# A change to a kernel

A Trainium2 kernel in raw Bass. Each change is traced through the code before it is run; then its result is given, and at the end why.

## The inputs

From the reference program:

~~~python
kernel_name = 'mk_vit_tower_cls_d1_tok_img512_r4_7e84dc'
~~~

The reference program's inputs, by name, type and shape:

~~~text
x: float32 [16, 96, 96, 3]
cls_tok: float32 [1, 1, 128]
L0_tok_conv_w: float32 [16, 16, 15, 128]
L0_tok_conv_b: float32 [128]
L0_tok_gamma: float32 [128]
L0_tok_beta: float32 [128]
L0_tok_dense_w: float32 [128, 128]
L0_tok_dense_b: float32 [128]
L0_attn_Wqkv: float32 [384, 128]
L0_attn_gamma: float32 [384]
L0_attn_beta: float32 [384]
L0_attn_Wproj: float32 [128, 128]
L0_attn_bproj: float32 [128]
L0_ffn_router_w: float32 [128, 8]
L0_ffn_w1: float32 [8, 128, 512]
L0_ffn_b1: float32 [8, 512]
L0_ffn_w2: float32 [8, 512, 128]
L0_ffn_b2: float32 [8, 128]
L0_ffn_gamma: float32 [8, 128]
L0_ffn_beta: float32 [8, 128]
~~~

## The kernel

This version passes the check below. Parts that the changes do not touch are left out, as marked.

~~~python
from contextlib import ExitStack
import numpy as np
import concourse.bass as bass
from concourse import mybir
F32 = mybir.dt.float32
BF16 = mybir.dt.bfloat16
F32R = mybir.dt.float32r
ALU = mybir.AluOpType
ACT = mybir.ActivationFunctionType
AX = mybir.AxisListType
B, IMG, CH, PATCH, D = 16, 96, 3, 16, 128
SIDE = IMG // PATCH
NP = SIDE * SIDE
NT = NP + 1
TOK = B * NT
PTOK = B * NP
TILES = -(-TOK // 128)
PAD = TILES * 128
HEADS, HD = 8, 16
E, F = 8, 512
FT = F // 128
BANK = 512
CUTS = ((0, BANK), (BANK, TOK))
PCUTS = ((0, BANK), (BANK, PTOK))
XROW = (IMG + 2) * CH
RNE = float(2 ** 23)
TIE = float(2 ** -22)
CAP = 4.0
V_B1, V_B2, V_CONVB, V_TG, V_TB, V_DENSEB, V_AG, V_AB, V_BPROJ, V_CLS, NV = 0, 32, 40, 41, 42, 43, 44, 47, 50, 51, 52
C_ID, C_CENTRE, C_NOT_LAST, C_NOT_FIRST, C_EVEN, C_ODD, C_RANK, C_TOP, C_BOTTOM, C_EPS, C_KEEP, CN = \
    0, 128, 256, 257, 258, 259, 260, 268, 269, 270, 273, 275
EPS = (1e-3, 1e-5, 1e-6)
# ... lines 33 to 49 left out
    def __init__(self, eng, sem):
        self.eng, self.sem, self.n = eng, sem, 0
    def mark(self, ins):
        self.n += 1
        ins.then_inc(self.sem, 1)
    def wait(self):
        self.eng.wait_ge(self.sem, self.n)
    def then(self, ins):
        self.mark(ins)
        self.wait()
def vit_layer(nc, consts, x, cls_tok, conv_w, conv_b, tok_g, tok_b, dense_w, dense_b, wqkv, attn_g, attn_b,
              wproj, bproj, router_w, w1, b1, w2, b2, ffn_g, ffn_b, out):
    with ExitStack() as ctx:
        def sb(name, shape, dt=F32):
            return ctx.enter_context(nc.sbuf_tensor(name, shape, dt))
        def sem(name):
            return ctx.enter_context(nc.semaphore(name))
        cst = sb("cst", [128, CN])
        ident = cst[:, C_ID:C_ID + 128]
        centre = cst[:, C_CENTRE:C_CENTRE + 128]
        evens = cst[:, C_KEEP:C_KEEP + 2]
        identb = sb("identb", [128, 128], BF16)
        ones = sb("ones", [128, 1])
        twos = sb("twos", [128, 128])
        vec = sb("vec", [64, 128])
        vecT = sb("vecT", [128, NV])
        vecC = sb("vecC", [128, NV])
        dw = sb("dw", [128, D])
        dwg = sb("dwg", [128, 2, D])
        c0 = sb("c0", [128, 2])
# ... lines 80 to 90 left out
        H = sb("H", [128, B, NT])
        Hc = sb("Hc", [128, B, NT])
        wt = sb("wt", [128, 4, D])
        wtT = sb("wtT", [128, 5, D])
# ... lines 95 to 105 left out
        A = sb("A", [128, 4, B // 2, 2 * NT], BF16)
# ... lines 107 to 109 left out
        rw = sb("rw", [128, E])
        L = sb("L", [128, TILES, E])
# ... lines 112 to 126 left out
        with ExitStack() as scope:
            def room(name, shape, dt=F32):
                return scope.enter_context(nc.sbuf_tensor(name, shape, dt))
# ... lines 130 to 132 left out
            XT = room("XT", [128, 8, PTOK])
# ... lines 134 to 145 left out
        with ExitStack() as scope:
            pre = scope.enter_context(nc.sbuf_tensor("pre", [128, 3, TOK], F32))
            pre2 = scope.enter_context(nc.sbuf_tensor("pre2", [128, 3, TOK], F32))
            spk = scope.enter_context(nc.sbuf_tensor("spk", [128, TOK], F32))
            spk2 = scope.enter_context(nc.sbuf_tensor("spk2", [128, TOK], F32))
            av0 = scope.enter_context(nc.sbuf_tensor("av0", [128, 4, 4, NT], F32))
            av = scope.enter_context(nc.sbuf_tensor("av", [128, B, NT], F32))
        hs = sb("hs", [128, 2, FT, TOK], F32R)
        X3p = sb("X3p", [128, 2, TOK], F32R)
        PS = ctx.enter_context(nc.psum_tensor("PS", [128, 8, BANK], F32))
        def wide(bank, cols):
            return PS[:, bank:bank + 2, :].rearrange("p b n -> p (b n)")[:, 0:cols]
        def halves(bank):
            return PS[:, bank:bank + 2, 0:TOK // 2]
        def in_halves(row):
            return row.rearrange("p (h n) -> p h n", h=2)
        def tile5(bank, t, rows=128):
            return PS[0:rows, bank + t // 4, (t % 4) * 128:(t % 4) * 128 + 128]
        s_cst, s_x, s_vec = sem("s_cst"), [sem("s_x0"), sem("s_x1")], sem("s_vec")
        s_halo_rows = sem("s_halo_rows")
        s_w = [sem(f"s_shift{i}") for i in range(5)]
        s_whalo, s_wt, s_dw, s_rw, s_w1, s_w2, s_gb = (sem(n) for n in
                                                      ("s_whalo", "s_wt", "s_dw", "s_rw", "s_w1", "s_w2", "s_gb"))
        pads = sem("pads")
        wpads = sem("wpads")
        tails = sem("tails")
        halo_ok = sem("halo_ok")
        px_act, px_dve = sem("px_act"), sem("px_dve")
        xt_ps, xt_act, xt_dve = sem("xt_ps"), sem("xt_act"), sem("xt_dve")
        small_ps, small_sb = sem("small_ps"), sem("small_sb")
        wk_ok, conv_ps, y_ok, sq_ok = sem("wk_ok"), sem("conv_ps"), sem("y_ok"), sem("sq_ok")
        dense_ok = sem("dense_ok")
# ... lines 178 to 195 left out
        dve_own, pool_own, act_own = sem("dve_own"), sem("pool_own"), sem("act_own")
        def gather(copy, k):
            m, c = k // 3, k % 3
            pix = xin[:, 1 + 8 * m:9 + 8 * m, CH:CH + IMG * CH].rearrange("p r (j w c) -> p j r w c", w=PATCH, c=CH)
            return copy(own_px[:, k, :, :].rearrange("p j (r w) -> p j r w", w=PATCH), pix[:, :, :, :, c])
        block = ctx.enter_context(nc.Block())
        @block.sync
        def _(sp):
            bands = x.rearrange("b (i r) w c -> (b i) r (w c)", r=PATCH)
            for m in range(2):
                nc.sync.dma_start(xin[:, 1 + 8 * m:9 + 8 * m, CH:CH + IMG * CH],
                                  bands[:, 8 * m:8 * m + 8, :]).then_inc(s_x[m], 16)
            nc.sync.dma_start(cst[:, :], consts).then_inc(s_cst, 16)
            sp.wait_ge(pads, 2)
            nc.sync.dma_start(xin[1:96, 0, CH:CH + IMG * CH], bands[0:95, PATCH - 1, :]).then_inc(s_halo_rows, 16)
            nc.sync.dma_start(xin[0:95, PATCH + 1, CH:CH + IMG * CH], bands[1:96, 0, :]).then_inc(s_halo_rows, 16)
            wq = conv_w.rearrange("i j c d -> (i j) (c d)")
            sp.wait_ge(wpads, 4)
            for s, step in ((0, 0), (1, 1), (2, -1), (3, PATCH), (4, -PATCH)):
                cols = slice(3 * s * D, (3 * s + 3) * D)
                if step == 0:
                    nc.sync.dma_start(wsh[:, 0, :, :], wq[:, cols].rearrange("(m q) n -> q m n", m=2)).then_inc(s_w[s], 16)
                    continue
                for m in range(2):
                    lo, hi = max(0, 128 * m + step), min(256, 128 * m + 128 + step)
                    nc.sync.dma_start(wsh[lo - step - 128 * m:hi - step - 128 * m, s, m, :],
                                      wq[lo:hi, cols]).then_inc(s_w[s], 16)
            nc.sync.dma_start(wt[:, 0:3, :], wqkv.rearrange("(k p) c -> p k c", p=128)).then_inc(s_wt, 16)
            nc.sync.dma_start(wt[:, 3, :], wproj).then_inc(s_wt, 16)
            nc.sync.dma_start(dw[:, :], dense_w).then_inc(s_dw, 16)
            nc.sync.dma_start(rw[:, :], router_w).then_inc(s_rw, 16)
            sides = (conv_w[:, 0, 3:6, :], conv_w[:, PATCH - 1, 6:9, :], conv_w[0, :, 9:12, :], conv_w[PATCH - 1, :, 12:15, :])
            for s, w in enumerate(sides):
                nc.sync.dma_start(wk[16 * s:16 * s + 16, 6:8, :], w[:, 0:3:2, :]).then_inc(s_whalo, 16)
                nc.sync.dma_start(wk[64 + 16 * s:80 + 16 * s, 6, :], w[:, 1, :]).then_inc(s_whalo, 16)
            nc.sync.dma_start(gbc[:, :, :].rearrange("p e d -> p (e d)"),
                              ffn_g.rearrange("e d -> (e d)").partition_broadcast(128)).then_inc(s_gb, 16)
            nc.sync.dma_start(fb[:, :], ffn_b).then_inc(s_gb, 16)
            for half in range(2):
                if half:
                    sp.wait_ge(w1_low, E // 2)
                    sp.wait_ge(w2_cen, E // 2)
                else:
                    sp.wait_ge(xt_ps, 16)
                four = slice(half * E // 2, (half + 1) * E // 2)
                nc.sync.dma_start(raw[:, 1, :, :].rearrange("p e (f d) -> p e f d", d=D),
                                  w2[four].rearrange("e (f p) d -> p e f d", p=128)).then_inc(s_w2, 16)
                nc.sync.dma_start(raw[:, 0, :, :], w1[four].rearrange("e p f -> p e f")).then_inc(s_w1, 16)
            def fill(e, slot):
                one = e if isinstance(e, int) else bass.ds(e, 1)
                src = parts[:, e, :, :] if isinstance(e, int) else parts[:, bass.ds(e, 1), :, :].rearrange("p o k f -> p (o k) f")
                nc.sync.dma_start(slot_w[:, slot, 0:2, :].bitcast(F32), src[:, 0:2, :].bitcast(F32)).then_inc(w1_slot[slot], 16)
                nc.sync.dma_start(slot_w[:, slot, 2:4, :].bitcast(F32), src[:, 2:4, :].bitcast(F32)).then_inc(w2_slot[slot], 16)
                nc.sync.dma_start(b1s[:, slot, :], vecT[:, bass.ds(e * FT + V_B1, FT)]).then_inc(b1_slot[slot], 16)
# ... lines 250 to 264 left out
            for t in range(TILES):
                sp.wait_ge(out_ok, t + 1)
                n = min(128, TOK - 128 * t)
                nc.sync.dma_start(rows[128 * t:128 * t + n, :], acc[0:n, t, :]).then_inc(s_out, 16)
            sp.wait_ge(s_out, 16 * TILES)
        @block.gpsimd
        def _(pool):
            for row, v in ((V_B1, b1.rearrange("e (f p) -> (e f) p", p=128)), (V_B2, b2),
                           (V_CONVB, conv_b.rearrange("(a d) -> a d", a=1)), (V_TG, tok_g.rearrange("(a d) -> a d", a=1)),
                           (V_TB, tok_b.rearrange("(a d) -> a d", a=1)), (V_DENSEB, dense_b.rearrange("(a d) -> a d", a=1)),
                           (V_AG, attn_g.rearrange("(k d) -> k d", d=D)), (V_AB, attn_b.rearrange("(k d) -> k d", d=D)),
                           (V_BPROJ, bproj.rearrange("(a d) -> a d", a=1)), (V_CLS, cls_tok.rearrange("a b d -> (a b) d"))):
                nc.gpsimd.dma_start(vec[row:row + v.shape[0], :], v).then_inc(s_vec, 16)
            xw = xin[:, :, :].rearrange("p r (w c) -> p r w c", c=CH)
            pool.wait_ge(pads, 3)
            pool.wait_ge(s_cst, 16)
            pool.wait_ge(s_x[0], 16)
            pool.wait_ge(s_x[1], 16)
# ... lines 283 to 289 left out
            for side, row, mask in ((2, 0, C_TOP), (3, PATCH + 1, C_BOTTOM)):
                for c in range(CH):
                    nc.gpsimd.tensor_scalar(
                        halo[:, :, c, side, :],
                        xw[:, row, 1:IMG + 1, c].rearrange("p (j w) -> p j w", w=PATCH),
                        cst[0:96, mask:mask + 1], None, ALU.mult).then_inc(halo_ok, 1)
            pool.wait_ge(small_sb, 2)
            pool.wait_ge(tails, 8)
            nc.gpsimd.tensor_scalar(H[:, :, 0], sq[:, 0:B], 0.0, vecT[:, V_CLS:V_CLS + 1], ALU.mult, ALU.add).then_inc(h_ok, 1)
            nc.gpsimd.tensor_scalar(Hc[:, :, 0], sq[:, 0:B], 0.0, vecC[:, V_CLS:V_CLS + 1], ALU.mult, ALU.add).then_inc(h_ok, 1)
            left = wtT[:, :, :]
            for part in range(2):
# ... lines 302 to 321 left out
            def low(e, f, begin=False):
                pool.wait_ge(hi_ok, e * FT + (f + 1))
                if not begin:
                    pool.wait_ge(mm2_done, e * FT + (f + 1 - FT))
                nc.gpsimd.tensor_tensor(hs[:, 1, f, :], rel[:, f % 2, :], hs[:, 0, f, :].bitcast(F32),
                                        ALU.subtract).then_inc(lo_pool, 1)
            def add(e):
                pool.wait_ge(z_ok, e + 2)
                gamma = gbc[:, e:e + 1, :] if isinstance(e, int) else gbc[:, bass.ds(e, 1), :]
                nc.gpsimd.tensor_tensor(zg[:, :, :], z[:, :, :], gamma.to_broadcast([128, TILES, D]), ALU.mult).then_inc(zg_ok, 1)
                pool.wait_ge(zg_ok, e + 1)
                pool.wait_ge(acc_ok, e + 1)
                nc.gpsimd.tensor_tensor(acc[:, :, :], acc[:, :, :], zg[:, :, :], ALU.add).then_inc(acc_ok, 1)
            def window(e, begin=False, end=False):
                low(e, 3, begin)
                if not begin:
                    add(e - 1)
                if not end:
                    low(e + 1, 1)
# ... lines 341 to 347 left out
        @block.tensor
        def _(pe):
            pe.wait_ge(s_cst, 16)
            pe.wait_ge(s_vec, 160)
            nc.tensor.transpose(PS[:, 4, 0:NV], vec[0:NV, :], ident[0:NV, 0:NV]).then_inc(small_ps, 1)
            def turn(k, half):
                n = 2 * k + half
                if n >= 4:
                    pe.wait_ge(xt_act if half == 0 else xt_dve, n // 2 - 1)
                for j in range(3):
                    pj = 3 * half + j
                    if k < 6:
                        pix, rows = own_px[:, k, pj, :], 128
                    elif k == 6:
                        pix, rows = halo[:, pj, 0:2, :, :].rearrange("p c s i -> p (c s i)"), 128
                    else:
                        pix, rows = halo[:, pj, 2, :, :].rearrange("p s i -> p (s i)"), 64
                    mm = nc.tensor.transpose(PS[0:rows, n % 4, 96 * j:96 * j + 96], pix, ident[0:96, 0:96])
                mm.then_inc(xt_ps, 1)
            for k in range(6):
                pe.wait_ge(px_act if k % 3 == 0 else px_dve, 1 + k // 3 if k % 3 == 0 else k - k // 3)
                for half in range(2):
                    turn(k, half)
            pe.wait_ge(small_sb, 1)
            nc.tensor.matmul(PS[:, 4, 128:128 + NV], centre, vecT[:, :], start=True, stop=True).then_inc(small_ps, 1)
            pe.wait_ge(halo_ok, 12)
            for k in (6, 7):
                for half in range(2):
                    turn(k, half)
            for k in range(8):
                if k == 2:
                    pe.wait_ge(s_wt, 32)
                    for v in range(4):
                        mm = nc.tensor.transpose(PS[:, 5, 128 * v:128 * v + 128], wt[:, v, :], ident)
                    mm.then_inc(small_ps, 1)
                    pe.wait_ge(s_dw, 16)
                    pe.wait_ge(small_sb, 2)
                    nc.tensor.matmul(PS[:, 4, 200:201], dw[:, :], vecT[:, V_TB:V_TB + 1], start=True, stop=True).then_inc(small_ps, 1)
                    pe.wait_ge(small_sb, 4)
                    nc.tensor.matmul(PS[:, 4, 202:203], centre, c0[:, 0:1], start=True, stop=True).then_inc(small_ps, 1)
                pe.wait_ge(wk_ok, k + 1)
                pe.wait_ge(xt_act, k + 1)
                pe.wait_ge(xt_dve, k + 1)
                rows = 128 if k < 7 else 64
                for n, (a, b) in enumerate(PCUTS):
                    mm = nc.tensor.matmul(PS[:, 6 + n, 0:b - a], wkc[0:rows, k, :], XT[0:rows, k, a:b],
                                          start=(k == 0), stop=(k == 7))
            mm.then_inc(conv_ps, 1)
            def squares(n, bank):
                pe.wait_ge(sq_ok, n)
                for t in range(TILES):
                    mm = nc.tensor.matmul(PS[:, bank, t:t + 1], sq[:, 128 * t:128 * t + 128], ones[:, :], start=True, stop=True)
                mm.then_inc(var_ps, 1)
            def spread(n, bank):
                for t in range(TILES):
                    pe.wait_ge(diag_ok, TILES * (n - 1) + t + 1)
                    mm = nc.tensor.matmul(tile5(bank, t), twos[:, :], diag[:, t, :], start=True, stop=True)
                mm.then_inc(bc_ps, 1)
# ... lines 406 to 408 left out
                for n, (a, b) in enumerate(PCUTS):
                    mm = nc.tensor.matmul(PS[:, 2 * v + n, 0:b - a], dwg[:, v, :], ysb[:, a:b], start=True, stop=True)
                mm.then_inc(t_ps, 1)
            squares(1, 6)
            pe.wait_ge(small_sb, 5)
            spread(1, 4)
            squares(2, 6)
# ... lines 416 to 424 left out
            def scores(rnd, banks):
                for p in range(4):
                    pr = 4 * rnd + p
                    for half in range(2):
                        col = NT * (2 * pr + half)
                        for hp in range(4):
                            mm = nc.tensor.matmul(
                                PS[64 * half:64 * half + 64, banks[hp], 2 * NT * p:2 * NT * p + 2 * NT],
                                kvs[32 * hp:32 * hp + 32, 0, col:col + 64], qe[32 * hp:32 * hp + 32, :, col:col + NT],
                                start=True, stop=True)
                mm.then_inc(sc_ps, 1)
# ... lines 436 to 480 left out
            def exact(bank, w, x, start, stop):
                for k, (i, j) in enumerate(((0, 0), (0, 1), (1, 0))):
                    for n in range(2):
                        mm = nc.tensor.matmul(PS[:, bank + n, 0:TOK // 2], w[i], x[j][:, n * TOK // 2:(n + 1) * TOK // 2],
                                              start=start and k == 0, stop=stop and k == 2)
                return mm
            def first(slot, f):
                exact(2 * (f % 2), [slot_w[:, slot, k, 128 * f:128 * f + 128] for k in (0, 1)],
                      [X3p[:, k, :] for k in (0, 1)], True, True).then_inc(g_ps, 1)
            def second(slot, f):
                exact(4, [slot_w[:, slot, k, 128 * f:128 * f + 128] for k in (2, 3)],
                      [hs[:, k, f, :] for k in (0, 1)], f == 0, f == FT - 1).then_inc(mm2_done, 1)
            def turn_back():
                for t in range(TILES):
                    mm = nc.tensor.transpose(tile5(6, t), ysum[:, 128 * t:128 * t + 128], ident)
                mm.then_inc(turn_ps, 1)
# ... lines 497 to 540 left out
            mm.then_inc(beta_ps, 1)
        @block.scalar
        def _(act):
            for m in range(2):
                act.wait_ge(s_x[m], 16)
                gather(nc.scalar.copy, 3 * m).then_inc(px_act, 1)
            act.wait_ge(small_ps, 1)
            nc.scalar.copy(vecT[:, :], PS[:, 4, 0:NV]).then_inc(small_sb, 1)
            def evacuate(k):
                rows = 128 if k < 7 else 64
                act.wait_ge(xt_ps, 2 * k + 1)
                nc.scalar.copy(
                    XT[0:rows, k, :].rearrange("p (q j) -> p j q", j=SIDE)[:, 0:3, :],
                    PS[0:rows, 2 * k % 4, 0:288].rearrange("p (j q) -> p j q", j=3)).then_inc(xt_act, 1)
            for k in range(6):
                evacuate(k)
            act.wait_ge(small_ps, 2)
            nc.scalar.copy(vecC[:, :], PS[:, 4, 128:128 + NV]).then_inc(small_sb, 1)
            evacuate(6)
            evacuate(7)
            act.wait_ge(small_ps, 3)
            nc.scalar.copy(wtT[:, 0:4, :], PS[:, 5, :].rearrange("p (k c) -> p k c", k=4)).then_inc(small_sb, 1)
            act.wait_ge(small_ps, 4)
            nc.scalar.activation(c0[:, 0:1], PS[:, 4, 200:201], ACT.Identity,
                                 bias=vecT[:, V_DENSEB:V_DENSEB + 1]).then_inc(small_sb, 1)
            act.wait_ge(small_ps, 5)
            nc.scalar.copy(c0[:, 1:2], PS[:, 4, 202:203]).then_inc(small_sb, 1)
            act.wait_ge(wcen_ok, 1)
            nc.scalar.copy(wpart[:, 0, :, :], wtT[:, :, :]).then_inc(wpart_ok, 1)
            for part in (1, 2):
                act.wait_ge(wrem_ok, part)
                nc.scalar.copy(wpart[:, part, :, :], wrem[:, part - 1, :, :]).then_inc(wpart_ok, 1)
            def high(e):
                at = e % (E // 2)
                act.wait_ge(s_w1, 16 * (e // 4 + 1))
                act.wait_ge(conv_ps, 1)
                nc.scalar.copy(parts[:, e, 0, :], raw[:, 0, at, :]).then_inc(w1_high, 1)
                act.wait_ge(w2_cen, e + 1)
                nc.scalar.copy(parts[:, e, 2, :], cen[:, e % 2, :]).then_inc(w2_high, 1)
# ... lines 580 to 584 left out
            def root(n):
                act.wait_ge(v_ok, n)
                nc.scalar.activation(r_s[:, :], r_v[:, :], ACT.Sqrt).then_inc(root_ok, 1)
            act.wait_ge(t_ps, 1)
            nc.scalar.copy(h0[:, 0, :], wide(0, PTOK)).then_inc(t_sb, 1)
            root(1)
            act.wait_ge(t_ps, 2)
            nc.scalar.copy(h0[:, 1, :], wide(2, PTOK)).then_inc(t_sb, 1)
            act.wait_ge(h0_ok, 1)
            nc.scalar.activation(Hc[:, :, 1:NT], h1[:, :].rearrange("p (b n) -> p b n", b=B), ACT.Identity,
                                 bias=c0[:, 1:2]).then_inc(h_ok, 1)
            act.wait_ge(h_ok, 3)
            nc.scalar.activation(sq[:, 0:TOK], Hc[:, :, :].rearrange("p b n -> p (b n)"), ACT.Square).then_inc(sq_ok, 1)
# ... lines 598 to 622 left out
            def relu(e, slot, f, pair, begin=False):
                act.wait_ge(g_ps, e * FT + (f + 1))
                if f == 0:
                    act.wait_ge(b1_slot[slot], pair * 16 + 16)
                if not begin:
                    act.wait_ge(hi_ok, e * FT + (f - 1))
                    act.wait_ge(lo_pool if f % 2 else lo_dve, e * 2 + f // 2)
                nc.scalar.activation(in_halves(rel[:, f % 2, :]), halves(2 * (f % 2)), ACT.Relu, bias=b1s[:, slot, f:f + 1]).then_inc(relu_ok, 1)
            def statistics(e):
                act.wait_ge(turn_ps, e + 1)
                for t in range(TILES):
                    nc.scalar.activation(junk[:, t, :], tile5(6, t), ACT.Square,
                                         accum_out=ssq[:, t:t + 1]).then_inc(ssq_ok, 1)
                act.wait_ge(ssq_ok, e * TILES + TILES)
                nc.scalar.activation(f_s[:, 0, :], ssq[:, :], ACT.Sqrt, scale=1.0 / D,
                                     bias=cst[:, C_EPS + 2:C_EPS + 3]).then_inc(froot, 1)
            def scale(e):
                act.wait_ge(ffac, e + 1)
                act.wait_ge(acc_ok, e + 1)
                for t in range(TILES):
                    zt = nc.scalar.activation(z[:, t, :], tile5(6, t), ACT.Copy, scale=frw[:, t:t + 1])
                zt.then_inc(z_ok, 1)
            def window(pair, slot, begin=False, end=False):
                e = pair * 2 + slot
                relu(e, slot, 2, pair)
                if not begin:
                    statistics(e - 1)
                relu(e, slot, 3, pair)
                if not end:
                    relu(e + 1, 1 - slot, 0, pair + slot)
                if not begin:
                    scale(e - 1)
                if not end:
                    relu(e + 1, 1 - slot, 1, pair + slot)
# ... lines 657 to 672 left out
        def _(dve):
            own = Steps(dve, dve_own)
            for row in (0, PATCH + 1):
                nc.vector.memset(xin[:, row, :], 0.0).then_inc(pads, 1)
            nc.vector.memset(xin[:, 1:PATCH + 1, :].rearrange("p r (w c) -> p r w c", c=CH)[:, :, 0:IMG + 2:IMG + 1, :],
                             0.0).then_inc(pads, 1)
            for s, rows, m in ((1, slice(96, 128), 1), (2, slice(0, 32), 0), (3, slice(96, 128), 1), (4, slice(0, 32), 0)):
                nc.vector.memset(wsh[rows, s, m, :], 0.0).then_inc(wpads, 1)
            for tile_, val in ((ones[:, :], 1.0), (twos[:, :], 2.0), (sq[:, :], 1.0), (kvs[:, :, TOK:PAD], 0.0),
                               (X3[:, TOK:PAD], 0.0), (ysum[:, TOK:PAD], 0.0), (acc[:, TILES - 1, :], 0.0)):
                nc.vector.memset(tile_, val).then_inc(tails, 1)
            dve.wait_ge(s_cst, 16)
            nc.vector.tensor_copy(identb[:, :], ident).then_inc(tails, 1)
            for m in range(2):
                dve.wait_ge(s_x[m], 16)
                for c in (1, 2):
                    gather(nc.vector.tensor_copy, 3 * m + c).then_inc(px_dve, 1)
            def evacuate(k):
                rows = 128 if k < 7 else 64
                dve.wait_ge(xt_ps, 2 * k + 2)
                nc.vector.tensor_copy(
                    XT[0:rows, k, :].rearrange("p (q j) -> p j q", j=SIDE)[:, 3:6, :],
                    PS[0:rows, (2 * k + 1) % 4, 0:288].rearrange("p (j q) -> p j q", j=3)).then_inc(xt_dve, 1)
            for k in range(6):
                evacuate(k)
            flat = [wk[:, 3 * m:3 * m + 3, :].rearrange("p c d -> p (c d)") for m in range(2)]
            dve.wait_ge(s_w[0], 16)
            for s in range(1, 5):
                dve.wait_ge(s_w[s], 32)
                for m in range(2):
                    before = wsh[:, 0, m, :] if s == 1 else flat[m]
                    if s > 1:
                        dve.wait_ge(dve_own, own.n - 1)
                    if s < 3:
                        mask = cst[:, C_NOT_LAST:C_NOT_LAST + 1] if s == 1 else cst[:, C_NOT_FIRST:C_NOT_FIRST + 1]
                        own.mark(nc.vector.scalar_tensor_tensor(flat[m], wsh[:, s, m, :], mask, before, ALU.mult, ALU.add))
                    else:
                        own.mark(nc.vector.tensor_tensor(flat[m], wsh[:, s, m, :], before, ALU.add))
            for lo, hi, rows in ((0, 3, 128), (3, 6, 128), (6, 7, 128), (7, 8, 64)):
                if lo == 6:
                    dve.wait_ge(s_whalo, 128)
                own.wait()
                own.then(nc.vector.tensor_reduce(mean8[0:rows, lo:hi], wk[0:rows, lo:hi, :], AX.X, ALU.add))
                own.then(nc.vector.tensor_scalar(nmean8[0:rows, lo:hi], mean8[0:rows, lo:hi], 1.0 / D, None, ALU.mult))
                nc.vector.tensor_tensor(wkc[0:rows, lo:hi, :], wk[0:rows, lo:hi, :],
                                        nmean8[0:rows, lo:hi].unsqueeze(2).to_broadcast([rows, hi - lo, D]),
                                        ALU.subtract).then_inc(wk_ok, hi - lo)
                if hi == 6:
                    for k in (6, 7):
                        evacuate(k)
            dve.wait_ge(s_dw, 16)
            dve.wait_ge(small_sb, 1)
            own.then(nc.vector.tensor_scalar(dwg[:, 0, :], dw[:, :], vecT[:, V_TG:V_TG + 1], None, ALU.mult))
            own.then(nc.vector.tensor_reduce(mean8[:, 0:1], dwg[:, 0, :], AX.X, ALU.add))
            own.then(nc.vector.tensor_scalar(nmean8[:, 0:1], mean8[:, 0:1], 1.0 / D, None, ALU.mult))
            nc.vector.tensor_scalar(dwg[:, 1, :], dwg[:, 0, :], nmean8[:, 0:1], None, ALU.subtract).then_inc(dense_ok, 2)
            dve.wait_ge(small_sb, 3)
            own.then(nc.vector.tensor_reduce(mean8[:, 1:2], wtT[:, 3, :], AX.X, ALU.add))
            own.then(nc.vector.tensor_scalar(nmean8[:, 1:2], mean8[:, 1:2], 1.0 / D, None, ALU.mult))
            nc.vector.tensor_scalar(wtT[:, 4, :], wtT[:, 3, :], nmean8[:, 1:2], None, ALU.subtract).then_inc(wcen_ok, 1)
            def row_means(e):
                dve.wait_ge(s_w2, 16 * (e // 4 + 1))
                own.then(nc.vector.tensor_reduce(w2s[:, e, :], raw[:, 1, e % (E // 2), :].rearrange("p (f d) -> p f d", d=D),
                                                 AX.X, ALU.add))
                nc.vector.tensor_scalar(w2m[:, e, :], w2s[:, e, :], 1.0 / D, None, ALU.mult).then_inc(w2m_ok, 1)
            for e in range(E // 2):
                row_means(e)
            def factor(n, bank):
                dve.wait_ge(var_ps, n)
                nc.vector.tensor_scalar(r_v[:, :], PS[:, bank, 0:TILES], 1.0 / D, EPS[n - 1], ALU.mult, ALU.add).then_inc(v_ok, 1)
                dve.wait_ge(root_ok, n)
                own.then(nc.vector.reciprocal(r_a[:, :], r_s[:, :]))
                own.then(nc.vector.tensor_tensor(r_b[:, :], r_v[:, :], r_a[:, :], ALU.mult))
                own.then(nc.vector.tensor_tensor(r_c[:, :], r_b[:, :], r_s[:, :], ALU.add))
                own.then(nc.vector.reciprocal(r_h[:, :], r_c[:, :]))
                for t in range(TILES):
                    nc.vector.tensor_scalar(diag[:, t, :], ident, r_h[:, t:t + 1], None, ALU.mult).then_inc(diag_ok, 1)
# ... lines 750 to 823 left out
            def bc(col):
                return col.unsqueeze(2).to_broadcast([128, TILES, E])
# ... lines 826 to 829 left out
            def best(level, values, top, pick):
                own.then(nc.vector.tensor_reduce(top, values, AX.X, ALU.max))
                own.then(nc.vector.tensor_tensor(g[0][:, :, :], values, bc(top), ALU.is_equal))
                own.then(nc.vector.tensor_tensor(g[1][:, :, :], g[0][:, :, :], rank, ALU.mult))
                own.then(nc.vector.tensor_reduce(gs[:, 5, :], g[1][:, :, :], AX.X, ALU.max))
                own.then(nc.vector.tensor_tensor(pick, g[1][:, :, :], bc(gs[:, 5, :]), ALU.is_equal))
# ... lines 836 to 839 left out
            def close_sum(e):
                dve.wait_ge(mm2_done, e * FT + FT)
                if not (isinstance(e, int) and e == 0):
                    dve.wait_ge(turn_ps, e)
                bias = vecC[:, V_B2 + e:V_B2 + e + 1] if isinstance(e, int) else vecC[:, bass.ds(e + V_B2, 1)]
                nc.vector.scalar_tensor_tensor(in_halves(ysum[:, 0:TOK]), halves(4), bias, in_halves(X3[:, 0:TOK]), ALU.add,
                                               ALU.add).then_inc(ysum_ok, 1)
            def split(e, f, begin=False):
                dve.wait_ge(relu_ok, e * FT + (f + 1))
                if not begin:
                    dve.wait_ge(mm2_done, e * FT + (f + 1 - FT))
                nc.vector.tensor_copy(hs[:, 0, f, :], rel[:, f % 2, :]).then_inc(hi_ok, 1)
                if f % 2 == 0:
                    dve.wait_ge(hi_ok, e * FT + (f + 1))
                    nc.vector.tensor_tensor(hs[:, 1, f, :], rel[:, f % 2, :], hs[:, 0, f, :].bitcast(F32),
                                            ALU.subtract).then_inc(lo_dve, 1)
# ... lines 856 to 871 left out
            def window(e, end=False):
                close_sum(e - 1)
                split(e, 2)
                split(e, 3)
                finish(e - 1)
                if not end:
                    split(e + 1, 0)
                    split(e + 1, 1)
# ... lines 880 to 911 left out
_INS = ['x', 'cls_tok', 'L0_tok_conv_w', 'L0_tok_conv_b', 'L0_tok_gamma', 'L0_tok_beta', 'L0_tok_dense_w',
        'L0_tok_dense_b', 'L0_attn_Wqkv', 'L0_attn_gamma', 'L0_attn_beta', 'L0_attn_Wproj', 'L0_attn_bproj',
        'L0_ffn_router_w', 'L0_ffn_w1', 'L0_ffn_b1', 'L0_ffn_w2', 'L0_ffn_b2', 'L0_ffn_gamma', 'L0_ffn_beta']
def kernel(**inputs):
    import concourse.bacc as _bacc
    from concourse.bass_utils import run_bass_kernel_spmd as _run
    nc = _bacc.Bacc("TRN2", target_bir_lowering=False, num_devices=1)
    arrays = {"consts_dram": constants()}
    for name in _INS:
        arrays[f"in_{name}_dram"] = np.ascontiguousarray(inputs[name])
    args = [nc.dram_tensor(n, a.shape, F32, kind="ExternalInput").ap() for n, a in arrays.items()]
    out = nc.dram_tensor("out_dram", (B, NT, D), F32, kind="ExternalOutput").ap()
    vit_layer(nc, *args, out)
    r = _run(nc, [arrays], core_ids=[0])
    return r.results[0]["out_dram"]
~~~

## The check

Each version is built for the chip and then run in the instruction-level simulator with its race detector on. The run must end, and the outputs must be finite and agree with the reference within bounds. A version can fail by a data race, a semaphore race, a deadlock, NaN or inf, wrong values, a read of memory that it has not written, or a refusal by the build. The simulator fills memory that was never written with NaN and refuses most reads of bytes that still belong to an earlier tile.

## Change 1, to the kernel above

~~~diff
--- before.py
+++ after.py
@@ -163,7 +163,7 @@
             return PS[0:rows, bank + t // 4, (t % 4) * 128:(t % 4) * 128 + 128]
         s_cst, s_x, s_vec = sem("s_cst"), [sem("s_x0"), sem("s_x1")], sem("s_vec")
         s_halo_rows = sem("s_halo_rows")
-        s_w = [sem(f"s_shift{i}") for i in range(5)]
+        s_w = [[sem(f"s_shift{i}_half{m}") for i in range(5)] for m in range(2)]
         s_whalo, s_wt, s_dw, s_rw, s_w1, s_w2, s_gb = (sem(n) for n in
                                                       ("s_whalo", "s_wt", "s_dw", "s_rw", "s_w1", "s_w2", "s_gb"))
         pads = sem("pads")
@@ -171,7 +171,7 @@
         tails = sem("tails")
         halo_ok = sem("halo_ok")
         px_act, px_dve = sem("px_act"), sem("px_dve")
-        xt_ps, xt_act, xt_dve = sem("xt_ps"), sem("xt_act"), sem("xt_dve")
+        xt_ps, xt_sb = sem("xt_ps"), sem("xt_sb")
         small_ps, small_sb = sem("small_ps"), sem("small_sb")
         wk_ok, conv_ps, y_ok, sq_ok = sem("wk_ok"), sem("conv_ps"), sem("y_ok"), sem("sq_ok")
         dense_ok = sem("dense_ok")
@@ -205,29 +205,32 @@
             for m in range(2):
                 nc.sync.dma_start(xin[:, 1 + 8 * m:9 + 8 * m, CH:CH + IMG * CH],
                                   bands[:, 8 * m:8 * m + 8, :]).then_inc(s_x[m], 16)
-            nc.sync.dma_start(cst[:, :], consts).then_inc(s_cst, 16)
+                if m == 0:
+                    nc.sync.dma_start(cst[:, :], consts).then_inc(s_cst, 16)
             sp.wait_ge(pads, 2)
             nc.sync.dma_start(xin[1:96, 0, CH:CH + IMG * CH], bands[0:95, PATCH - 1, :]).then_inc(s_halo_rows, 16)
             nc.sync.dma_start(xin[0:95, PATCH + 1, CH:CH + IMG * CH], bands[1:96, 0, :]).then_inc(s_halo_rows, 16)
             wq = conv_w.rearrange("i j c d -> (i j) (c d)")
             sp.wait_ge(wpads, 4)
-            for s, step in ((0, 0), (1, 1), (2, -1), (3, PATCH), (4, -PATCH)):
-                cols = slice(3 * s * D, (3 * s + 3) * D)
-                if step == 0:
-                    nc.sync.dma_start(wsh[:, 0, :, :], wq[:, cols].rearrange("(m q) n -> q m n", m=2)).then_inc(s_w[s], 16)
-                    continue
-                for m in range(2):
+            for m in range(2):
+                for s, step in ((0, 0), (1, 1), (2, -1), (3, PATCH), (4, -PATCH)):
                     lo, hi = max(0, 128 * m + step), min(256, 128 * m + 128 + step)
                     nc.sync.dma_start(wsh[lo - step - 128 * m:hi - step - 128 * m, s, m, :],
-                                      wq[lo:hi, cols]).then_inc(s_w[s], 16)
+                                      wq[lo:hi, 3 * s * D:(3 * s + 3) * D]).then_inc(s_w[m][s], 16)
             nc.sync.dma_start(wt[:, 0:3, :], wqkv.rearrange("(k p) c -> p k c", p=128)).then_inc(s_wt, 16)
             nc.sync.dma_start(wt[:, 3, :], wproj).then_inc(s_wt, 16)
-            nc.sync.dma_start(dw[:, :], dense_w).then_inc(s_dw, 16)
-            nc.sync.dma_start(rw[:, :], router_w).then_inc(s_rw, 16)
             sides = (conv_w[:, 0, 3:6, :], conv_w[:, PATCH - 1, 6:9, :], conv_w[0, :, 9:12, :], conv_w[PATCH - 1, :, 12:15, :])
             for s, w in enumerate(sides):
                 nc.sync.dma_start(wk[16 * s:16 * s + 16, 6:8, :], w[:, 0:3:2, :]).then_inc(s_whalo, 16)
                 nc.sync.dma_start(wk[64 + 16 * s:80 + 16 * s, 6, :], w[:, 1, :]).then_inc(s_whalo, 16)
+            nc.sync.dma_start(dw[:, :], dense_w).then_inc(s_dw, 16)
+            for row, v in ((V_B1, b1.rearrange("e (f p) -> (e f) p", p=128)), (V_B2, b2),
+                           (V_CONVB, conv_b.rearrange("(a d) -> a d", a=1)), (V_TG, tok_g.rearrange("(a d) -> a d", a=1)),
+                           (V_TB, tok_b.rearrange("(a d) -> a d", a=1)), (V_DENSEB, dense_b.rearrange("(a d) -> a d", a=1)),
+                           (V_AG, attn_g.rearrange("(k d) -> k d", d=D)), (V_AB, attn_b.rearrange("(k d) -> k d", d=D)),
+                           (V_BPROJ, bproj.rearrange("(a d) -> a d", a=1)), (V_CLS, cls_tok.rearrange("a b d -> (a b) d"))):
+                nc.sync.dma_start(vec[row:row + v.shape[0], :], v).then_inc(s_vec, 16)
+            nc.sync.dma_start(rw[:, :], router_w).then_inc(s_rw, 16)
             nc.sync.dma_start(gbc[:, :, :].rearrange("p e d -> p (e d)"),
                               ffn_g.rearrange("e d -> (e d)").partition_broadcast(128)).then_inc(s_gb, 16)
             nc.sync.dma_start(fb[:, :], ffn_b).then_inc(s_gb, 16)
@@ -236,7 +239,7 @@
                     sp.wait_ge(w1_low, E // 2)
                     sp.wait_ge(w2_cen, E // 2)
                 else:
-                    sp.wait_ge(xt_ps, 16)
+                    sp.wait_ge(xt_ps, 8)
                 four = slice(half * E // 2, (half + 1) * E // 2)
                 nc.sync.dma_start(raw[:, 1, :, :].rearrange("p e (f d) -> p e f d", d=D),
                                   w2[four].rearrange("e (f p) d -> p e f d", p=128)).then_inc(s_w2, 16)
@@ -269,12 +272,8 @@
             sp.wait_ge(s_out, 16 * TILES)
         @block.gpsimd
         def _(pool):
-            for row, v in ((V_B1, b1.rearrange("e (f p) -> (e f) p", p=128)), (V_B2, b2),
-                           (V_CONVB, conv_b.rearrange("(a d) -> a d", a=1)), (V_TG, tok_g.rearrange("(a d) -> a d", a=1)),
-                           (V_TB, tok_b.rearrange("(a d) -> a d", a=1)), (V_DENSEB, dense_b.rearrange("(a d) -> a d", a=1)),
-                           (V_AG, attn_g.rearrange("(k d) -> k d", d=D)), (V_AB, attn_b.rearrange("(k d) -> k d", d=D)),
-                           (V_BPROJ, bproj.rearrange("(a d) -> a d", a=1)), (V_CLS, cls_tok.rearrange("a b d -> (a b) d"))):
-                nc.gpsimd.dma_start(vec[row:row + v.shape[0], :], v).then_inc(s_vec, 16)
+            for s, rows, m in ((2, slice(0, 32), 0), (4, slice(0, 32), 0), (1, slice(96, 128), 1), (3, slice(96, 128), 1)):
+                nc.gpsimd.memset(wsh[rows, s, m, :], 0.0).then_inc(wpads, 1)
             xw = xin[:, :, :].rearrange("p r (w c) -> p r w c", c=CH)
             pool.wait_ge(pads, 3)
             pool.wait_ge(s_cst, 16)
@@ -293,7 +292,7 @@
                         halo[:, :, c, side, :],
                         xw[:, row, 1:IMG + 1, c].rearrange("p (j w) -> p j w", w=PATCH),
                         cst[0:96, mask:mask + 1], None, ALU.mult).then_inc(halo_ok, 1)
-            pool.wait_ge(small_sb, 2)
+            pool.wait_ge(small_sb, 3)
             pool.wait_ge(tails, 8)
             nc.gpsimd.tensor_scalar(H[:, :, 0], sq[:, 0:B], 0.0, vecT[:, V_CLS:V_CLS + 1], ALU.mult, ALU.add).then_inc(h_ok, 1)
             nc.gpsimd.tensor_scalar(Hc[:, :, 0], sq[:, 0:B], 0.0, vecC[:, V_CLS:V_CLS + 1], ALU.mult, ALU.add).then_inc(h_ok, 1)
@@ -348,51 +347,47 @@
         @block.tensor
         def _(pe):
             pe.wait_ge(s_cst, 16)
-            pe.wait_ge(s_vec, 160)
-            nc.tensor.transpose(PS[:, 4, 0:NV], vec[0:NV, :], ident[0:NV, 0:NV]).then_inc(small_ps, 1)
-            def turn(k, half):
-                n = 2 * k + half
-                if n >= 4:
-                    pe.wait_ge(xt_act if half == 0 else xt_dve, n // 2 - 1)
-                for j in range(3):
-                    pj = 3 * half + j
+            def turn(k):
+                if k >= 2:
+                    pe.wait_ge(xt_sb, k - 1)
+                for j in range(SIDE):
                     if k < 6:
-                        pix, rows = own_px[:, k, pj, :], 128
+                        pix, rows = own_px[:, k, j, :], 128
                     elif k == 6:
-                        pix, rows = halo[:, pj, 0:2, :, :].rearrange("p c s i -> p (c s i)"), 128
+                        pix, rows = halo[:, j, 0:2, :, :].rearrange("p c s i -> p (c s i)"), 128
                     else:
-                        pix, rows = halo[:, pj, 2, :, :].rearrange("p s i -> p (s i)"), 64
-                    mm = nc.tensor.transpose(PS[0:rows, n % 4, 96 * j:96 * j + 96], pix, ident[0:96, 0:96])
+                        pix, rows = halo[:, j, 2, :, :].rearrange("p s i -> p (s i)"), 64
+                    mm = nc.tensor.transpose(PS[0:rows, 2 * (k % 2) + j // 3, 96 * (j % 3):96 * (j % 3) + 96], pix,
+                                             ident[0:96, 0:96])
                 mm.then_inc(xt_ps, 1)
             for k in range(6):
-                pe.wait_ge(px_act if k % 3 == 0 else px_dve, 1 + k // 3 if k % 3 == 0 else k - k // 3)
-                for half in range(2):
-                    turn(k, half)
-            pe.wait_ge(small_sb, 1)
-            nc.tensor.matmul(PS[:, 4, 128:128 + NV], centre, vecT[:, :], start=True, stop=True).then_inc(small_ps, 1)
-            pe.wait_ge(halo_ok, 12)
-            for k in (6, 7):
-                for half in range(2):
-                    turn(k, half)
+                pe.wait_ge(px_dve if k % 3 == 2 else px_act, 1 + k // 3 if k % 3 == 2 else 2 * (k // 3) + k % 3 + 1)
+                turn(k)
             for k in range(8):
-                if k == 2:
+                if k == 3:
+                    pe.wait_ge(halo_ok, 12)
+                    turn(6)
+                    turn(7)
+                if k == 5:
                     pe.wait_ge(s_wt, 32)
                     for v in range(4):
                         mm = nc.tensor.transpose(PS[:, 5, 128 * v:128 * v + 128], wt[:, v, :], ident)
                     mm.then_inc(small_ps, 1)
-                    pe.wait_ge(s_dw, 16)
+                    pe.wait_ge(s_vec, 160)
+                    nc.tensor.transpose(PS[:, 4, 0:NV], vec[0:NV, :], ident[0:NV, 0:NV]).then_inc(small_ps, 1)
+                if k == 7:
                     pe.wait_ge(small_sb, 2)
-                    nc.tensor.matmul(PS[:, 4, 200:201], dw[:, :], vecT[:, V_TB:V_TB + 1], start=True, stop=True).then_inc(small_ps, 1)
-                    pe.wait_ge(small_sb, 4)
-                    nc.tensor.matmul(PS[:, 4, 202:203], centre, c0[:, 0:1], start=True, stop=True).then_inc(small_ps, 1)
+                    nc.tensor.matmul(PS[:, 4, 128:128 + NV], centre, vecT[:, :], start=True, stop=True).then_inc(small_ps, 1)
                 pe.wait_ge(wk_ok, k + 1)
-                pe.wait_ge(xt_act, k + 1)
-                pe.wait_ge(xt_dve, k + 1)
+                pe.wait_ge(xt_sb, k + 1)
                 rows = 128 if k < 7 else 64
                 for n, (a, b) in enumerate(PCUTS):
                     mm = nc.tensor.matmul(PS[:, 6 + n, 0:b - a], wkc[0:rows, k, :], XT[0:rows, k, a:b],
                                           start=(k == 0), stop=(k == 7))
             mm.then_inc(conv_ps, 1)
+            pe.wait_ge(s_dw, 16)
+            pe.wait_ge(small_sb, 3)
+            nc.tensor.matmul(PS[:, 4, 200:201], dw[:, :], vecT[:, V_TB:V_TB + 1], start=True, stop=True).then_inc(small_ps, 1)
             def squares(n, bank):
                 pe.wait_ge(sq_ok, n)
                 for t in range(TILES):
@@ -409,6 +404,8 @@
                 for n, (a, b) in enumerate(PCUTS):
                     mm = nc.tensor.matmul(PS[:, 2 * v + n, 0:b - a], dwg[:, v, :], ysb[:, a:b], start=True, stop=True)
                 mm.then_inc(t_ps, 1)
+            pe.wait_ge(small_sb, 4)
+            nc.tensor.matmul(PS[:, 4, 202:203], centre, c0[:, 0:1], start=True, stop=True).then_inc(small_ps, 1)
             squares(1, 6)
             pe.wait_ge(small_sb, 5)
             spread(1, 4)
@@ -541,30 +538,29 @@
             mm.then_inc(beta_ps, 1)
         @block.scalar
         def _(act):
-            for m in range(2):
+            def own_pixels(m):
                 act.wait_ge(s_x[m], 16)
-                gather(nc.scalar.copy, 3 * m).then_inc(px_act, 1)
-            act.wait_ge(small_ps, 1)
-            nc.scalar.copy(vecT[:, :], PS[:, 4, 0:NV]).then_inc(small_sb, 1)
+                for c in (0, 1):
+                    gather(nc.scalar.copy, 3 * m + c).then_inc(px_act, 1)
             def evacuate(k):
                 rows = 128 if k < 7 else 64
-                act.wait_ge(xt_ps, 2 * k + 1)
+                act.wait_ge(xt_ps, k + 1)
+                at = 2 * (k % 2)
                 nc.scalar.copy(
-                    XT[0:rows, k, :].rearrange("p (q j) -> p j q", j=SIDE)[:, 0:3, :],
-                    PS[0:rows, 2 * k % 4, 0:288].rearrange("p (j q) -> p j q", j=3)).then_inc(xt_act, 1)
-            for k in range(6):
+                    XT[0:rows, k, :].rearrange("p (q b j) -> p b j q", j=3, b=2),
+                    PS[0:rows, at:at + 2, 0:288].rearrange("p b (j q) -> p b j q", j=3)).then_inc(xt_sb, 1)
+            own_pixels(0)
+            evacuate(0)
+            evacuate(1)
+            own_pixels(1)
+            for k in range(2, 8):
                 evacuate(k)
+            act.wait_ge(small_ps, 1)
+            nc.scalar.copy(wtT[:, 0:4, :], PS[:, 5, :].rearrange("p (k c) -> p k c", k=4)).then_inc(small_sb, 1)
             act.wait_ge(small_ps, 2)
+            nc.scalar.copy(vecT[:, :], PS[:, 4, 0:NV]).then_inc(small_sb, 1)
+            act.wait_ge(small_ps, 3)
             nc.scalar.copy(vecC[:, :], PS[:, 4, 128:128 + NV]).then_inc(small_sb, 1)
-            evacuate(6)
-            evacuate(7)
-            act.wait_ge(small_ps, 3)
-            nc.scalar.copy(wtT[:, 0:4, :], PS[:, 5, :].rearrange("p (k c) -> p k c", k=4)).then_inc(small_sb, 1)
-            act.wait_ge(small_ps, 4)
-            nc.scalar.activation(c0[:, 0:1], PS[:, 4, 200:201], ACT.Identity,
-                                 bias=vecT[:, V_DENSEB:V_DENSEB + 1]).then_inc(small_sb, 1)
-            act.wait_ge(small_ps, 5)
-            nc.scalar.copy(c0[:, 1:2], PS[:, 4, 202:203]).then_inc(small_sb, 1)
             act.wait_ge(wcen_ok, 1)
             nc.scalar.copy(wpart[:, 0, :, :], wtT[:, :, :]).then_inc(wpart_ok, 1)
             for part in (1, 2):
@@ -585,11 +581,16 @@
             def root(n):
                 act.wait_ge(v_ok, n)
                 nc.scalar.activation(r_s[:, :], r_v[:, :], ACT.Sqrt).then_inc(root_ok, 1)
+            act.wait_ge(small_ps, 4)
+            nc.scalar.activation(c0[:, 0:1], PS[:, 4, 200:201], ACT.Identity,
+                                 bias=vecT[:, V_DENSEB:V_DENSEB + 1]).then_inc(small_sb, 1)
             act.wait_ge(t_ps, 1)
             nc.scalar.copy(h0[:, 0, :], wide(0, PTOK)).then_inc(t_sb, 1)
             root(1)
             act.wait_ge(t_ps, 2)
             nc.scalar.copy(h0[:, 1, :], wide(2, PTOK)).then_inc(t_sb, 1)
+            act.wait_ge(small_ps, 5)
+            nc.scalar.copy(c0[:, 1:2], PS[:, 4, 202:203]).then_inc(small_sb, 1)
             act.wait_ge(h0_ok, 1)
             nc.scalar.activation(Hc[:, :, 1:NT], h1[:, :].rearrange("p (b n) -> p b n", b=B), ACT.Identity,
                                  bias=c0[:, 1:2]).then_inc(h_ok, 1)
@@ -676,57 +677,44 @@
                 nc.vector.memset(xin[:, row, :], 0.0).then_inc(pads, 1)
             nc.vector.memset(xin[:, 1:PATCH + 1, :].rearrange("p r (w c) -> p r w c", c=CH)[:, :, 0:IMG + 2:IMG + 1, :],
                              0.0).then_inc(pads, 1)
-            for s, rows, m in ((1, slice(96, 128), 1), (2, slice(0, 32), 0), (3, slice(96, 128), 1), (4, slice(0, 32), 0)):
-                nc.vector.memset(wsh[rows, s, m, :], 0.0).then_inc(wpads, 1)
             for tile_, val in ((ones[:, :], 1.0), (twos[:, :], 2.0), (sq[:, :], 1.0), (kvs[:, :, TOK:PAD], 0.0),
                                (X3[:, TOK:PAD], 0.0), (ysum[:, TOK:PAD], 0.0), (acc[:, TILES - 1, :], 0.0)):
                 nc.vector.memset(tile_, val).then_inc(tails, 1)
-            dve.wait_ge(s_cst, 16)
-            nc.vector.tensor_copy(identb[:, :], ident).then_inc(tails, 1)
-            for m in range(2):
+            def own_pixels(m):
                 dve.wait_ge(s_x[m], 16)
-                for c in (1, 2):
-                    gather(nc.vector.tensor_copy, 3 * m + c).then_inc(px_dve, 1)
-            def evacuate(k):
-                rows = 128 if k < 7 else 64
-                dve.wait_ge(xt_ps, 2 * k + 2)
-                nc.vector.tensor_copy(
-                    XT[0:rows, k, :].rearrange("p (q j) -> p j q", j=SIDE)[:, 3:6, :],
-                    PS[0:rows, (2 * k + 1) % 4, 0:288].rearrange("p (j q) -> p j q", j=3)).then_inc(xt_dve, 1)
-            for k in range(6):
-                evacuate(k)
-            flat = [wk[:, 3 * m:3 * m + 3, :].rearrange("p c d -> p (c d)") for m in range(2)]
-            dve.wait_ge(s_w[0], 16)
-            for s in range(1, 5):
-                dve.wait_ge(s_w[s], 32)
-                for m in range(2):
-                    before = wsh[:, 0, m, :] if s == 1 else flat[m]
-                    if s > 1:
-                        dve.wait_ge(dve_own, own.n - 1)
-                    if s < 3:
-                        mask = cst[:, C_NOT_LAST:C_NOT_LAST + 1] if s == 1 else cst[:, C_NOT_FIRST:C_NOT_FIRST + 1]
-                        own.mark(nc.vector.scalar_tensor_tensor(flat[m], wsh[:, s, m, :], mask, before, ALU.mult, ALU.add))
-                    else:
-                        own.mark(nc.vector.tensor_tensor(flat[m], wsh[:, s, m, :], before, ALU.add))
-            for lo, hi, rows in ((0, 3, 128), (3, 6, 128), (6, 7, 128), (7, 8, 64)):
-                if lo == 6:
-                    dve.wait_ge(s_whalo, 128)
-                own.wait()
+                gather(nc.vector.tensor_copy, 3 * m + 2).then_inc(px_dve, 1)
+            def centred(lo, hi, rows):
                 own.then(nc.vector.tensor_reduce(mean8[0:rows, lo:hi], wk[0:rows, lo:hi, :], AX.X, ALU.add))
                 own.then(nc.vector.tensor_scalar(nmean8[0:rows, lo:hi], mean8[0:rows, lo:hi], 1.0 / D, None, ALU.mult))
                 nc.vector.tensor_tensor(wkc[0:rows, lo:hi, :], wk[0:rows, lo:hi, :],
                                         nmean8[0:rows, lo:hi].unsqueeze(2).to_broadcast([rows, hi - lo, D]),
                                         ALU.subtract).then_inc(wk_ok, hi - lo)
-                if hi == 6:
-                    for k in (6, 7):
-                        evacuate(k)
+            own_pixels(0)
+            own_pixels(1)
+            dve.wait_ge(s_cst, 16)
+            for m in range(2):
+                flat = wk[:, 3 * m:3 * m + 3, :].rearrange("p c d -> p (c d)")
+                dve.wait_ge(s_w[m][0], 16)
+                for s in range(1, 5):
+                    dve.wait_ge(s_w[m][s], 16)
+                    if s < 3:
+                        mask = cst[:, C_NOT_LAST:C_NOT_LAST + 1] if s == 1 else cst[:, C_NOT_FIRST:C_NOT_FIRST + 1]
+                        own.then(nc.vector.scalar_tensor_tensor(flat, wsh[:, s, m, :], mask,
+                                                                wsh[:, 0, m, :] if s == 1 else flat, ALU.mult, ALU.add))
+                    else:
+                        own.then(nc.vector.tensor_tensor(flat, wsh[:, s, m, :], flat, ALU.add))
+                centred(3 * m, 3 * m + 3, 128)
+            dve.wait_ge(s_whalo, 128)
+            centred(6, 7, 128)
+            centred(7, 8, 64)
+            nc.vector.tensor_copy(identb[:, :], ident).then_inc(tails, 1)
             dve.wait_ge(s_dw, 16)
-            dve.wait_ge(small_sb, 1)
+            dve.wait_ge(small_sb, 2)
             own.then(nc.vector.tensor_scalar(dwg[:, 0, :], dw[:, :], vecT[:, V_TG:V_TG + 1], None, ALU.mult))
             own.then(nc.vector.tensor_reduce(mean8[:, 0:1], dwg[:, 0, :], AX.X, ALU.add))
             own.then(nc.vector.tensor_scalar(nmean8[:, 0:1], mean8[:, 0:1], 1.0 / D, None, ALU.mult))
             nc.vector.tensor_scalar(dwg[:, 1, :], dwg[:, 0, :], nmean8[:, 0:1], None, ALU.subtract).then_inc(dense_ok, 2)
-            dve.wait_ge(small_sb, 3)
+            dve.wait_ge(small_sb, 1)
             own.then(nc.vector.tensor_reduce(mean8[:, 1:2], wtT[:, 3, :], AX.X, ALU.add))
             own.then(nc.vector.tensor_scalar(nmean8[:, 1:2], mean8[:, 1:2], 1.0 / D, None, ALU.mult))
             nc.vector.tensor_scalar(wtT[:, 4, :], wtT[:, 3, :], nmean8[:, 1:2], None, ALU.subtract).then_inc(wcen_ok, 1)
~~~

### Trace

1. The diff, hunk by hunk.
 - `s_w` becomes 2×5 semaphores.
 - `xt_act`/`xt_dve` become `xt_sb`.
 - SP: `cst` loads between the two `xin` halves. `wsh` loads go half by half. `dw` moves later, and the ten `vec` loads move from GpSimd to SP. The `raw` gate becomes `xt_ps >= 8`.
 - GpSimd: the four `wsh` memsets arrive. The `H`/`Hc` gate becomes `small_sb >= 3`.
 - PE: `turn(k)` does six transposes into two banks. The small jobs in banks 4 and 5 are reordered.
 - ACT: gathers colours 0 and 1, does every evacuation, and has a new `small_sb` order. The `c0` writes come later.
 - DVE: loses evacuations and memsets, centres per half, writes `identb` later, and waits `small_sb` 2 then 1.

2. `wsh` loads. Do they meet the zero rows? For s=1, m=1: lo=129, hi=256, destination rows 1..127 before shift, so `lo - step - 128` = 0 to 127. For s=2, m=0: lo=0, hi=127, rows 1..127. For s=3, m=1: lo=144, rows 0..111. For s=4, m=0: hi=112, rows 16..127. Step 0 gives rows 0..127 in both halves. The memsets cover 96:128 for (1,1),(3,1) and 0:32 for (2,0),(4,0), so every row left out is zeroed. `sp.wait_ge(wpads, 4)` needs all four, and GpSimd is now the only incrementer. Each `s_w[m][s]` gets one DMA, and DVE waits 16, the full count.

3. DVE sums. Each half runs s=1..4 with `own.then`, so the in-place `flat` is complete before its next reader, as is `wk` before `centred`. In `centred`, reduce and scale are both waited on. `wk_ok` reaches 3, 6, 7, 8. For k=6 and 7, `s_whalo >= 128` is eight DMAs at 16; they write `wk[:, 6:8]`, apart from columns 0..5. Column 7 is read only in rows 0..63, which are written. The masks are read after `s_cst`. Later writes to `nmean8[:, 0:1]` come several waited DVE instructions after the old reader, on what the Trainium skill calls a strict FIFO queue. The count agrees.

4. Gather counts. ACT increments `px_act` for k=0,1,3,4; DVE increments `px_dve` for 2,5. PE waits: k=0 act 1, k=1 act 2, k=2 dve 1, k=3 act 3, k=4 act 4, k=5 dve 2. All match. ACT runs pixels 0, evacuate 0 and 1, then pixels 1; PE gets through turns 0 and 1 with only the first half, so no cycle forms there.

5. Banks 0..3. Turn k uses banks 2(k%2) and the next. Turn 2 waits `xt_sb` 1, turn 5 waits 4, turn 7 waits 6; each is the evacuation of turn k-2, so no bank is rewritten while ACT reads it. The other pair is a different bank, which the PSUM page of the Trainium skill allows. Evacuation: `XT` is split (q b j) with 96·2·3 = 576, column 6q+3b+j; PSUM bank b, column 96j+q. Transpose j lands at bank j//3, column 96(j%3), so the values match the earlier layout. The access is a partition and three free dimensions on both sides, and unwritten columns 288..511 are not read.

6. Can PE and ACT block each other at k=3? Turn 6 needs `halo_ok` 12, which comes from GpSimd after pads and input DMAs, and `xt_sb` 5. No printed GpSimd wait before that needs PE. Left out: lines 283 to 289, two sides of the halo. At k=7 the conv waits `xt_sb` 8 and `wk_ok` 8, neither needing conv results.

7. The `small_ps`/`small_sb` order. PE: 1 wt in bank 5, 2 vec in bank 4, 3 centre, 4 column 200, 5 column 202. ACT: 1 `wtT`, 2 `vecT`, 3 `vecC`, 4 and 5 `c0`. Before job 3 PE waits `small_sb` 2, before job 4 waits 3, before job 5 waits 4. Bank 4 is thus never written while ACT reads it. Between, conv accumulates only in banks 6 and 7, so start flags in banks 4 and 5 do not clear its bits. `spread(1, 4)` waits `small_sb` 5, after the last read of bank 4.

8. Readers of those results. DVE needs `vecT`: waits 2. It needs `wtT`: waits 1, already passed. GpSimd needs `vecT` and `vecC`: waits 3. ACT's bias `vecT` for `c0` follows `small_ps` 4, which PE raised after `small_sb` 3. Bias `c0[:, 1:2]` follows `h0_ok`; the printed PE order puts `small_sb` 5 before `spread(1)`. The making of `h0_ok` is left out.

9. One link became weaker: `conv_ps` used to follow `small_sb` 4, and now follows only 2, while `vecC` is 3. Does a reader of `vecC` after conv lose its order? The conv bias line is left out. If ACT reads it, ACT has first passed `wrem_ok`; the printed lines place the `left`/part loop after GpSimd's wait on `small_sb` 3, though the increments are left out. If DVE reads it, its printed waits on `small_sb` itself reach only 2, but the printed read in `close_sum` follows `mm2_done`, which PE raises after its wait on `small_sb` 3. A reader in the left-out lines remains unseen, not a finding.

10. Cycle after conv. ACT waits `small_ps` 4; PE raises it after `s_dw` and `small_sb` 3, both earlier. ACT then needs `t_ps` 1; `root(1)` needs `var_ps` 1, which PE issues in `squares(1, 6)` before its wait on `small_sb` 5. Job 5 needs `small_sb` 4, given before ACT's `t_ps` wait. ACT then copies v=1, takes `small_ps` 5 and gives `small_sb` 5. No loop.

11. The `raw` gate. `xt_ps` now counts one per turn, so 8 means the same event as 16 did: every reader of `own_px` and `halo` done, and through them the gathers and masks reading `xin`. DVE's sums of `wsh` were already later than the old gate, as was conv's read of `XT`. All DMAs that turns, `wk`, `vec` and `dw` need are issued before SP stops at the gate.

12. `identb` now raises the eighth `tails` late. GpSimd waits `tails` 8; DVE reaches it after `s_w` and `s_whalo`, where GpSimd's memsets are already done. No cycle. The ten `vec` DMAs total 160, on an HWDGE queue with no cast, and PE waits 160 before the transpose.

13. Weighing: the riskiest new access is PE rewriting a bank pair while ACT evacuates two banks at once, closed by `pe.wait_ge(xt_sb, k - 1)`. The bank 4 reuse is closed by waits 2, 3, 4 and 5. What remains is an unseen reader of `vecC` or of a removed name. The forecast is a pass.

Verdict before the run: it passes the check (chance of passing: 82 in 100).

### Result

The version passed the check.

## Why change 1 passed

A near version failed with a semaphore race:

~~~text
SemaphoreRace: DVE (I-1415) waits for semaphore $105 s_shift0 >= 16, which can be met by SP (I-59) (incremented it to 16) and also by SP (I-64) (incremented it to 32): on hardware the wait may pass after either.
~~~

From that version to this one:

~~~diff
--- before.py
+++ after.py
@@ -164,5 +164,5 @@
         s_cst, s_x, s_vec = sem("s_cst"), [sem("s_x0"), sem("s_x1")], sem("s_vec")
         s_halo_rows = sem("s_halo_rows")
-        s_w = [sem(f"s_shift{i}") for i in range(5)]
+        s_w = [[sem(f"s_shift{i}_half{m}") for i in range(5)] for m in range(2)]
         s_whalo, s_wt, s_dw, s_rw, s_w1, s_w2, s_gb = (sem(n) for n in
                                                       ("s_whalo", "s_wt", "s_dw", "s_rw", "s_w1", "s_w2", "s_gb"))
@@ -217,5 +217,5 @@
                     lo, hi = max(0, 128 * m + step), min(256, 128 * m + 128 + step)
                     nc.sync.dma_start(wsh[lo - step - 128 * m:hi - step - 128 * m, s, m, :],
-                                      wq[lo:hi, 3 * s * D:(3 * s + 3) * D]).then_inc(s_w[s], 16)
+                                      wq[lo:hi, 3 * s * D:(3 * s + 3) * D]).then_inc(s_w[m][s], 16)
             nc.sync.dma_start(wt[:, 0:3, :], wqkv.rearrange("(k p) c -> p k c", p=128)).then_inc(s_wt, 16)
             nc.sync.dma_start(wt[:, 3, :], wproj).then_inc(s_wt, 16)
@@ -293,5 +293,5 @@
                         xw[:, row, 1:IMG + 1, c].rearrange("p (j w) -> p j w", w=PATCH),
                         cst[0:96, mask:mask + 1], None, ALU.mult).then_inc(halo_ok, 1)
-            pool.wait_ge(small_sb, 2)
+            pool.wait_ge(small_sb, 3)
             pool.wait_ge(tails, 8)
             nc.gpsimd.tensor_scalar(H[:, :, 0], sq[:, 0:B], 0.0, vecT[:, V_CLS:V_CLS + 1], ALU.mult, ALU.add).then_inc(h_ok, 1)
@@ -695,7 +695,7 @@
             for m in range(2):
                 flat = wk[:, 3 * m:3 * m + 3, :].rearrange("p c d -> p (c d)")
-                dve.wait_ge(s_w[0], 16 * (m + 1))
+                dve.wait_ge(s_w[m][0], 16)
                 for s in range(1, 5):
-                    dve.wait_ge(s_w[s], 16 * (m + 1))
+                    dve.wait_ge(s_w[m][s], 16)
                     if s < 3:
                         mask = cst[:, C_NOT_LAST:C_NOT_LAST + 1] if s == 1 else cst[:, C_NOT_FIRST:C_NOT_FIRST + 1]
~~~

The race in the message is gone because each `wsh` load now has its own semaphore. The load loop runs half by half, so DVE starts summing half 0 while the loads of half 1 may still be in flight. That early start is the delicate point. The lines that keep it right are `.then_inc(s_w[m][s], 16)` and `dve.wait_ge(s_w[m][s], 16)`: one DMA, one full count.

The near version shared `s_w[s]` between the halves and waited `16 * (m + 1)`. Its message names the pair: the wait `s_shift0 >= 16` can be met by I-59 or I-64. Only two DMAs increment `s_shift0` there, the s=0 loads of half 0 and half 1; the ids are five apart, the length of the inner loop over `s`.

The rule behind the message: a wait must not be meetable by an increment it did not count, unless that increment is ordered after the wait or after the increments it counted. The DMA page agrees, since a count of 16 is posted by up to 16 SDMA engines that finish independently, and a later DMA's early increments can fill an earlier one's count. DVE could then sum `wsh` rows that have not landed; this was not run on a chip.

The same diff also raises GpSimd's wait on `small_sb` from 2 to 3. In the new order a count of 2 covers only `wtT` and `vecT`, while the write of `Hc[:, :, 0]` reads `vecC`, which ACT writes third. The message does not report that fault.

The passing kernel before the change also shared `s_w[s]` for s=1 to 4, but waited 32, the total of both loads, which no single load could supply; s=0 was one DMA waited at 16.

The trace in hindsight. The forecast was right. Step 2 decided it with "Each `s_w[m][s]` gets one DMA, and DVE waits 16, the full count", though it did not say what sharing would have broken, and step 13 ranked the PSUM bank rewrite as the riskiest access instead.

One slip: step 2 gives "`lo - step - 128` = 0 to 127" for s=1, m=1; the slice is 0:127, so rows 0..126, and row 127 is covered by the zeroed 96:128. The conclusion stands. Step 11 is also loose: no printed wait orders DVE's sums of `wsh` against the old gate, so they were unprotected by it rather than "already later" than it.

Steps 6, 8 and 9 touch left-out lines. The pass shows that the unseen `vecC` readers of step 9 gave the checker no race, and that the removed names have no unseen user.

To carry over. When a wait on all of several DMAs is split so that a consumer starts after the first, check that each partial wait has a semaphore no other DMA increments, unless that DMA is ordered after the wait or after the DMAs it counts; a threshold of 16 on one shared by unordered DMAs does not say which DMA landed.
